# Reworked pipeline tail of the three-layer GCN kernel: split last aggregation and output passes, bn_aggr for the final graph, and DMA issue moved between queues

A Trainium2 kernel in raw Bass, reviewed for correctness before it was run.

## The reference

~~~python
import numpy as np
import jax
import jax.numpy as jnp
def _softmax(x, axis=-1):
    return jax.nn.softmax(x, axis=axis)
def _gelu(x):
    return jax.nn.gelu(x, approximate=True)
def _silu(x):
    return jax.nn.silu(x)
def _sigmoid(x):
    return jax.nn.sigmoid(x)
def _layernorm(x, axis=-1, eps=1e-05):
    m = jnp.mean(x, axis=axis, keepdims=True)
    v = jnp.var(x, axis=axis, keepdims=True)
    return (x - m) / jnp.sqrt(v + eps)
def _scatter_add(tgt, idx, src, axis=0):
    return tgt.at[idx].add(src)
def _segment_sum(src, seg, n):
    return jax.ops.segment_sum(src, seg, n)
kernel_name = 'mk_adj_resnorm_d1_adj_r2_0b89c5'
def setup_inputs(seed: int=0):
    np.random.seed(seed)
    _w = jnp.asarray
    def _rec_inputs():
        import jax
        import jax.numpy as jnp
        _gk = jax.random.key(seed)
        x = -0.0003929 + 0.9999 * jax.random.normal(jax.random.fold_in(_gk, 1), (16, 512, 256), jnp.float32)
        _a = jax.random.bernoulli(jax.random.fold_in(_gk, 2), 0.015625, (16, 512, 512))
        _a = jnp.logical_or(_a, jnp.swapaxes(_a, -1, -2))
        _a = jnp.logical_or(_a, jnp.eye(512, dtype=bool))
        _af = _a.astype(jnp.float32)
        _af = _af * jax.random.uniform(jax.random.fold_in(_gk, 3), (16, 512, 512), jnp.float32, 0.05, 1)
        adj = _af
        return (x, adj)
    x, adj = _rec_inputs()
    def _L0_gnn_setup():
        import jax, jax.numpy as jnp
        import numpy as np
        B, N, F_IN, F_HID, F_OUT = (32, 512, 256, 256, 256)
        def _gcn_layer(x, adj, W, b):
            support = jnp.einsum('bnf,fh->bnh', x, W)
            return jnp.einsum('bnm,bmh->bnh', adj, support) + b
        key = jax.random.key(seed)
        ks = jax.random.split(key, 8)
        def xavier(k, fan_in, fan_out):
            bound = float(np.sqrt(6.0 / (fan_in + fan_out)))
            return jax.random.uniform(k, (fan_in, fan_out), jnp.float32, -bound, bound)
        return {'batch_graph': jax.random.normal(ks[0], (B, N, F_IN), jnp.float32), 'adj': jax.random.uniform(ks[1], (B, N, N), jnp.float32), 'W1': xavier(ks[2], F_IN, F_HID), 'b1': jnp.zeros((F_HID,), jnp.float32), 'W2': xavier(ks[3], F_HID, F_HID), 'b2': jnp.zeros((F_HID,), jnp.float32), 'W3': xavier(ks[4], F_HID, F_OUT), 'b3': jnp.zeros((F_OUT,), jnp.float32)}
    _L0_gnn_all = _L0_gnn_setup()
    _L0_gnn_in = {k: v for k, v in _L0_gnn_all.items() if k in ('W1', 'b1', 'W2', 'b2', 'W3', 'b3')}
    del _L0_gnn_all
    return {'x': x, 'adj': adj, 'L0_gnn_W1': _L0_gnn_in['W1'], 'L0_gnn_b1': _L0_gnn_in['b1'], 'L0_gnn_W2': _L0_gnn_in['W2'], 'L0_gnn_b2': _L0_gnn_in['b2'], 'L0_gnn_W3': _L0_gnn_in['W3'], 'L0_gnn_b3': _L0_gnn_in['b3']}
def reference(x, adj, L0_gnn_W1, L0_gnn_b1, L0_gnn_W2, L0_gnn_b2, L0_gnn_W3, L0_gnn_b3):
    import jax
    import jax.numpy as jnp
    def _L0_gnn_ref(batch_graph, adj, W1, b1, W2, b2, W3, b3):
        import jax, jax.numpy as jnp
        import numpy as np
        B, N, F_IN, F_HID, F_OUT = (32, 512, 256, 256, 256)
        def _gcn_layer(x, adj, W, b):
            support = jnp.einsum('bnf,fh->bnh', x, W)
            return jnp.einsum('bnm,bmh->bnh', adj, support) + b
        x = jax.nn.relu(_gcn_layer(batch_graph, adj, W1, b1))
        x = jax.nn.relu(_gcn_layer(x, adj, W2, b2))
        out = _gcn_layer(x, adj, W3, b3)
        return out
    x = _layernorm(x + _L0_gnn_ref(x, adj, L0_gnn_W1, L0_gnn_b1, L0_gnn_W2, L0_gnn_b2, L0_gnn_W3, L0_gnn_b3), axis=-1)
    return x
_drawn_inputs = setup_inputs
def setup_inputs(seed=0):
    import zlib
    import numpy as np
    out = dict(_drawn_inputs(seed))
    spreads = {'L0_gnn_b1': (0.0, 0.1), 'L0_gnn_b2': (0.0, 0.8), 'L0_gnn_b3': (0.0, 2.0)}
    factors = {}
    for name, (base, spread) in spreads.items():
        noise = np.random.default_rng([zlib.crc32(name.encode()), seed]).standard_normal(out[name].shape)
        drawn = base * np.exp(spread * noise) if base else spread * noise
        out[name] = jnp.asarray(drawn.astype(out[name].dtype))
    for name, factor in factors.items():
        out[name] = (out[name] * factor).astype(out[name].dtype)
    return out
~~~

## The kernel before

This version passed the check below.

~~~python
from contextlib import ExitStack
import concourse.bass as bass
from concourse import mybir
P = 128
SLOTS = 3
SQ = 32
BANK = 512
EPS = 1e-5
WARM_UP = 9
DMA = 16
ALU = mybir.AluOpType
ACT = mybir.ActivationFunctionType
F32 = mybir.dt.float32
F32R = mybir.dt.float32r
def gcn_resnorm(nc, x, adj, W1, b1, W2, b2, W3, b3, out):
    B, N, F = x.shape
    MT = N // P
    FT = F // P
    HALVES = MT * F // BANK
    PER_BANK = MT // HALVES
    assert N == BANK and FT == HALVES == 2 and MT == 4
    ROUNDS = (B - 2) // SLOTS
    LOOPED = ROUNDS * SLOTS
    x_dram = x.rearrange("b (t p) f -> b p t f", p=P)
    adj_dram = adj.rearrange("b (t p) m -> b t p m", p=P)
    QUADS = P // SQ
    squares_dram = adj.rearrange("b (n j) (k a i) -> b a j k n i", j=SQ, a=QUADS, i=SQ)
    out_dram = out.rearrange("b (t p) f -> b p t f", p=P)
    with ExitStack() as ctx:
        def sb(name, shape, dt=F32):
            return ctx.enter_context(nc.sbuf_tensor(name, shape, dt))
        def bank(name):
            return ctx.enter_context(nc.psum_tensor(name, [P, BANK], F32))
        def sem(name):
            return ctx.enter_context(nc.semaphore(name))
        ident = sb("ident", [P, P])
        zeros = sb("zeros", [P, BANK], mybir.dt.bfloat16)
        w_raw = sb("w_raw", [P, 3, FT, F])
        w_hi = sb("w_hi", [P, 3, FT, F], F32R)
        w_lo = sb("w_lo", [P, 3, FT, F], F32R)
        b1_col = sb("b1_col", [P, FT])
        b2_col = sb("b2_col", [P, FT])
        b3_rows = sb("b3_rows", [P, MT, F])
        minus_half = sb("minus_half", [P, PER_BANK])
        adj_raw = [sb(f"adj_raw{s}", [P, MT, N]) for s in range(SLOTS)]
        adjT_hi = [sb(f"adjT_hi{s}", [P, MT, N], F32R) for s in range(SLOTS)]
        adjT_lo = [sb(f"adjT_lo{s}", [P, MT, N], F32R) for s in range(SLOTS)]
        x_rows = [sb(f"x_rows{s}", [P, MT, F]) for s in range(SLOTS)]
        x_hi = sb("x_hi", [P, MT, F], F32R)
        x_lo = sb("x_lo", [P, MT, F], F32R)
        axT_hi = sb("axT_hi", [P, FT, N], F32R)
        axT_lo = sb("axT_lo", [P, FT, N], F32R)
        h1T_hi = sb("h1T_hi", [P, FT, N], F32R)
        h1T_lo = sb("h1T_lo", [P, FT, N], F32R)
        h2T_hi = sb("h2T_hi", [P, FT, N], F32R)
        h2T_lo = sb("h2T_lo", [P, FT, N], F32R)
        s2_hi = sb("s2_hi", [P, MT, F], F32R)
        s2_lo = sb("s2_lo", [P, MT, F], F32R)
        s3_hi = sb("s3_hi", [P, MT, F], F32R)
        s3_lo = sb("s3_lo", [P, MT, F], F32R)
        y = [sb(f"y{s}", [P, MT, F]) for s in range(SLOTS)]
        stats = sb("stats", [P, MT, 6])
        mean_sum = sb("mean_sum", [P, MT])
        mean_gap = sb("mean_gap", [P, MT])
        squares = sb("squares", [P, MT])
        gap_square = sb("gap_square", [P, MT])
        mean = sb("mean", [P, MT])
        var_eps = sb("var_eps", [P, MT])
        rstd = sb("rstd", [P, MT])
        turned = [bank(f"turned{k}") for k in range(2)]
        acc_a = [bank(f"acc_a{k}") for k in range(2)]
        acc_b = [bank(f"acc_b{k}") for k in range(2)]
        acc_c = [bank(f"acc_c{k}") for k in range(2)]
        first_turned = turned + acc_b
        HALF_PARTS = [(i, range(i * PER_BANK, (i + 1) * PER_BANK), acc_c[i]) for i in range(HALVES)]
        LAST_PARTS = [(i, range(i, i + 1), acc) for i, acc in enumerate([acc_c[0], turned[0], turned[1], acc_c[1]])]
        tile_loaded = [sem(f"tile_loaded{t}") for t in range(MT)]
        second_loaded = sem("second_loaded")
        adj_loaded = [sem(f"adj_loaded{s}") for s in range(SLOTS)]
        x_loaded = [sem(f"x_loaded{s}") for s in range(SLOTS)]
        w_loaded = [sem(f"w_loaded{n}") for n in range(3)]
        bias_loaded = sem("bias_loaded")
        stored = [sem(f"stored{s}") for s in range(SLOTS)]
        const_set = sem("const_set")
        ident_ready, zeros_ready = sem("ident_ready"), sem("zeros_ready")
        w_hi_ready, w_lo_ready = sem("w_hi_ready"), sem("w_lo_ready")
        x_hi_ready, x_lo_ready = sem("x_hi_ready"), sem("x_lo_ready")
        x_biased = sem("x_biased")
        squares_turned = sem("squares_turned")
        turn_done = sem("turn_done")
        ax_done, h1_done, s2_done = sem("ax_done"), sem("h1_done"), sem("s2_done")
        h2_done, s3_done, y_done = sem("h2_done"), sem("s3_done"), sem("y_done")
        adjT_hi_ready, adjT_lo_ready = sem("adjT_hi_ready"), sem("adjT_lo_ready")
        ax_hi_ready, ax_lo_ready = sem("ax_hi_ready"), sem("ax_lo_ready")
        h1_hi_ready, h1_lo_ready = sem("h1_hi_ready"), sem("h1_lo_ready")
        s2_hi_ready, s2_lo_ready = sem("s2_hi_ready"), sem("s2_lo_ready")
        h2_hi_ready, h2_lo_ready = sem("h2_hi_ready"), sem("h2_lo_ready")
        s3_hi_ready, s3_lo_ready = sem("s3_hi_ready"), sem("s3_lo_ready")
        h1_relu_done, h2_relu_done = sem("h1_relu_done"), sem("h2_relu_done")
        y_added = sem("y_added")
        stats_done, pair_done = sem("stats_done"), sem("pair_done")
        gap_done, mean_ready, var_ready = sem("gap_done"), sem("mean_ready"), sem("var_ready")
        rstd_ready, y_normed = sem("rstd_ready"), sem("y_normed")
        def graph(r, u):
            return r * SLOTS + u
        def dma_count(r, u):
            return DMA * (r + u // SLOTS + 1)
        block = ctx.enter_context(nc.Block())
        @block.sync
        def _(sp):
            def load_adj(r, u):
                s, c = u % SLOTS, graph(r, u)
                for a in range(QUADS):
                    part = adj_raw[s][a * SQ:(a + 1) * SQ].rearrange("j k (n i) -> j k n i", i=SQ)
                    sp.dma_start(part, squares_dram[c, a]).then_inc(adj_loaded[s], DMA)
            def load_x(r, u):
                sp.dma_start(x_rows[u % SLOTS][:], x_dram[graph(r, u)]).then_inc(x_loaded[u % SLOTS], DMA)
            def load_w(n, w):
                sp.dma_start(w_raw[:, n], w.rearrange("(t p) h -> p t h", p=P)).then_inc(w_loaded[n], DMA)
            def store(r, u, parts):
                s, b = u % SLOTS, graph(r, u)
                for i, tiles, _ in parts:
                    sp.wait_ge(y_normed, 2 * b + i + 1)
                    mine = slice(tiles.start, tiles.stop)
                    sp.dma_start(out_dram[b, :, mine], y[s][:, mine]).then_inc(stored[s], DMA)
            def step(r, u, load):
                b = graph(r, u)
                if load:
                    sp.wait_ge(adjT_hi_ready, MT * (b + 1))
                    load_adj(r, u + SLOTS)
                store(r, u, HALF_PARTS)
                sp.wait_ge(stored[u % SLOTS], 2 * dma_count(r, u))
                if load:
                    load_x(r, u + SLOTS)
            load_x(0, 0)
            for t in range(MT):
                sp.dma_start(adj_raw[0][:, t], adj_dram[0, t]).then_inc(tile_loaded[t], DMA)
            load_w(0, W1)
            load_w(1, W2)
            load_w(2, W3)
            sp.dma_start(adj_raw[1][:], adj_dram[1].rearrange("t p m -> p t m")).then_inc(second_loaded, DMA)
            load_x(0, 1)
            load_adj(0, 2)
            load_x(0, 2)
            with sp.Fori(0, ROUNDS) as r:
                for u in range(SLOTS):
                    step(r, u, True)
            for b in range(LOOPED, B - 1):
                step(0, b, b + SLOTS < B)
            store(0, B - 1, LAST_PARTS)
            sp.wait_ge(stored[(B - 1) % SLOTS], 2 * dma_count(0, B - 1 - SLOTS) + DMA * len(LAST_PARTS))
        @block.gpsimd
        def _(pool):
            def lo_of_x(r, u):
                s, c = u % SLOTS, graph(r, u)
                pool.wait_ge(x_hi_ready, c + 1)
                nc.gpsimd.tensor_tensor(x_lo[:], x_rows[s][:], x_hi[:].bitcast(F32), ALU.subtract
                                        ).then_inc(x_lo_ready, 1)
            def bias_x(r, u):
                s, b = u % SLOTS, graph(r, u)
                pool.wait_ge(x_lo_ready, b + 1)
                nc.gpsimd.tensor_tensor(x_rows[s][:], x_rows[s][:], b3_rows[:], ALU.add).then_inc(x_biased, 1)
            def root(r, u, parts):
                b = graph(r, u)
                for i, tiles, _ in parts:
                    mine = slice(tiles.start, tiles.stop)
                    pool.wait_ge(var_ready, 2 * b + i + 1)
                    nc.gpsimd.tensor_tensor(rstd[:, mine], var_eps[:, mine], minus_half[:, :len(tiles)], ALU.pow
                                            ).then_inc(rstd_ready, 1)
            def step(r, u, split):
                bias_x(r, u)
                if split:
                    lo_of_x(r, u + 2)
                root(r, u, HALF_PARTS)
            nc.gpsimd.memset(ident[:], 0.0).then_inc(const_set, 1)
            nc.gpsimd.memset(minus_half[:], -0.5).then_inc(const_set, 1)
            pool.wait_ge(const_set, 2)
            nc.gpsimd.affine_select(out=ident[:], in_=ident[:], compare_op=ALU.not_equal, fill=1.0, base=0,
                                    pattern=[[-1, P]], channel_multiplier=1).then_inc(ident_ready, 1)
            lo_of_x(0, 0)
            pool.wait_ge(bias_loaded, 3 * DMA)
            lo_of_x(0, 1)
            with pool.Fori(0, ROUNDS) as r:
                for u in range(SLOTS):
                    step(r, u, True)
            for b in range(LOOPED, B - 1):
                step(0, b, b + 2 < B)
            bias_x(0, B - 1)
            root(0, B - 1, LAST_PARTS)
        @block.tensor
        def _(pe):
            def three_passes(acc, st_hi, st_lo, mv_hi, mv_lo, start, stop):
                nc.tensor.matmul(acc, st_hi, mv_hi, start=start, stop=False)
                nc.tensor.matmul(acc, st_hi, mv_lo, start=False, stop=False)
                return nc.tensor.matmul(acc, st_lo, mv_hi, start=False, stop=stop)
            def turn_first():
                for j in range(MT):
                    pe.wait_ge(tile_loaded[j], DMA)
                    for k in range(MT):
                        mm = nc.tensor.transpose(first_turned[k][:, j * P:(j + 1) * P],
                                                 adj_raw[0][:, j, k * P:(k + 1) * P], ident[:])
                        if j == MT - 1:
                            mm.then_inc(turn_done, 1)
            def turn_second(k):
                pe.wait_ge(second_loaded, DMA)
                pe.wait_ge(adjT_lo_ready, MT + k - 1)
                for j in range(MT):
                    mm = nc.tensor.transpose(turned[k % 2][:, j * P:(j + 1) * P],
                                             adj_raw[1][:, j, k * P:(k + 1) * P], ident[:])
                mm.then_inc(turn_done, 1)
            def aggregate(r, u):
                s, c = u % SLOTS, graph(r, u)
                pe.wait_ge(x_lo_ready, c + 1)
                tiles = [slice(f * P, (f + 1) * P) for f in range(FT)]
                for k in range(MT):
                    pe.wait_ge(adjT_hi_ready, MT * c + k + 1)
                    for f in range(FT):
                        nc.tensor.matmul(acc_a[f][:], x_hi[:, k, tiles[f]], adjT_hi[s][:, k],
                                         start=k == 0, stop=False)
                        nc.tensor.matmul(acc_a[f][:], x_lo[:, k, tiles[f]], adjT_hi[s][:, k],
                                         start=False, stop=False)
                    pe.wait_ge(adjT_lo_ready, MT * c + k + 1)
                    for f in range(FT):
                        mm = nc.tensor.matmul(acc_a[f][:], x_hi[:, k, tiles[f]], adjT_lo[s][:, k],
                                              start=False, stop=k == MT - 1)
                        if k == MT - 1:
                            mm.then_inc(ax_done, 1)
            def dense1(r, u):
                c = graph(r, u)
                for h in range(FT):
                    cols = slice(h * P, (h + 1) * P)
                    for k in range(FT):
                        if h == 0:
                            pe.wait_ge(ax_lo_ready, 2 * c + k + 1)
                        mm = three_passes(acc_c[h][:], w_hi[:, 0, k, cols], w_lo[:, 0, k, cols],
                                          axT_hi[:, k], axT_lo[:, k], k == 0, k == FT - 1)
                    mm.then_inc(h1_done, 1)
            def support(acc, hT_hi, hT_lo, layer, lo_ready, done, c):
                for first in range(PER_BANK):
                    pair = range(first, MT, PER_BANK)
                    for k in range(FT):
                        if first == 0:
                            pe.wait_ge(lo_ready, 2 * c + k + 1)
                        for m in pair:
                            cols = slice(m * P, (m + 1) * P)
                            mm = three_passes(acc[m // PER_BANK][:, first * F:(first + 1) * F],
                                              hT_hi[:, k, cols], hT_lo[:, k, cols],
                                              w_hi[:, layer, k], w_lo[:, layer, k], k == 0, k == FT - 1)
                            if first == PER_BANK - 1 and k == FT - 1:
                                mm.then_inc(done, 1)
            def support2(r, u):
                support(acc_b, h1T_hi, h1T_lo, 1, h1_lo_ready, s2_done, graph(r, u))
            def support3(r, u):
                support(acc_a, h2T_hi, h2T_lo, 2, h2_lo_ready, s3_done, graph(r, u))
            def hidden2(r, u):
                s, b = u % SLOTS, graph(r, u)
                for h in range(FT):
                    cols = slice(h * P, (h + 1) * P)
                    for k in range(MT):
                        if h == 0 and k % PER_BANK == 0:
                            pe.wait_ge(s2_lo_ready, 2 * b + (k // PER_BANK) + 1 if k else 2 * b + 2)
                        mm = three_passes(acc_b[h][:], s2_hi[:, k, cols], s2_lo[:, k, cols],
                                          adjT_hi[s][:, k], adjT_lo[s][:, k], k == 0, k == MT - 1)
                    mm.then_inc(h2_done, 1)
            def output(r, u, parts):
                s, b = u % SLOTS, graph(r, u)
                pe.wait_ge(s3_lo_ready, 2 * b + 2)
                for _, tiles, acc in parts:
                    for n in tiles:
                        cols = slice(n * P, (n + 1) * P)
                        at = (n - tiles[0]) * F
                        for k in range(MT):
                            mm = three_passes(acc[:, at:at + F], adjT_hi[s][:, k, cols], adjT_lo[s][:, k, cols],
                                              s3_hi[:, k], s3_lo[:, k], k == 0, k == MT - 1)
                    mm.then_inc(y_done, 1)
            def step(r, u):
                aggregate(r, u + 1)
                hidden2(r, u)
                dense1(r, u + 1)
                support3(r, u)
                support2(r, u + 1)
                output(r, u, HALF_PARTS)
            pe.wait_ge(zeros_ready, 1)
            for _ in range(WARM_UP):
                nc.tensor.matmul(acc_a[0][:], zeros[:, :P], zeros[:], start=True, stop=True)
            pe.wait_ge(ident_ready, 1)
            turn_first()
            aggregate(0, 0)
            turn_second(0)
            turn_second(1)
            pe.wait_ge(w_lo_ready, 1)
            dense1(0, 0)
            pe.wait_ge(w_lo_ready, 3)
            turn_second(2)
            turn_second(3)
            support2(0, 0)
            with pe.Fori(0, ROUNDS) as r:
                for u in range(SLOTS):
                    step(r, u)
            for b in range(LOOPED, B - 2):
                step(0, b)
            aggregate(0, B - 1)
            hidden2(0, B - 2)
            dense1(0, B - 1)
            support3(0, B - 2)
            support2(0, B - 1)
            output(0, B - 2, HALF_PARTS[:1])
            hidden2(0, B - 1)
            output(0, B - 2, HALF_PARTS[1:])
            support3(0, B - 1)
            pe.wait_ge(y_added, 2 * (B - 1))
            output(0, B - 1, LAST_PARTS)
        @block.scalar
        def _(act):
            def hi_of_turn(r, u, k):
                if isinstance(r, int) and u < 2:
                    source = (first_turned if u == 0 else turned * 2)[k]
                    act.wait_ge(turn_done, MT * u + k + 1)
                else:
                    source = turned[k % 2]
                    act.wait_ge(squares_turned, MT * graph(r, u - 2) + k + 1)
                nc.scalar.activation(adjT_hi[u % SLOTS][:, k], source[:], ACT.Copy).then_inc(adjT_hi_ready, 1)
            def hi_of(hi, acc, done, ready, c):
                for half in range(2):
                    act.wait_ge(done, 2 * c + half + 1)
                    nc.scalar.activation(hi[half], acc[half][:], ACT.Copy).then_inc(ready, 1)
            def relu_hi_of(hi, acc, bias, done, relu_done, ready, c):
                for half in range(2):
                    act.wait_ge(done, 2 * c + half + 1)
                    nc.scalar.activation(acc[half][:], acc[half][:], ACT.Relu, bias=bias[:, half:half + 1]
                                         ).then_inc(relu_done, 1)
                    act.wait_ge(relu_done, 2 * c + half + 1)
                    nc.scalar.activation(hi[half], acc[half][:], ACT.Copy).then_inc(ready, 1)
            rows = lambda t: [t[:, k] for k in range(FT)]
            nodes = lambda t: [t[:, h * PER_BANK:(h + 1) * PER_BANK].rearrange("p t f -> p (t f)")
                               for h in range(HALVES)]
            def ax(c):
                hi_of(rows(axT_hi), acc_a, ax_done, ax_hi_ready, c)
            def h1(c):
                relu_hi_of(rows(h1T_hi), acc_c, b1_col, h1_done, h1_relu_done, h1_hi_ready, c)
            def s2(c):
                hi_of(nodes(s2_hi), acc_b, s2_done, s2_hi_ready, c)
            def h2(c):
                relu_hi_of(rows(h2T_hi), acc_b, b2_col, h2_done, h2_relu_done, h2_hi_ready, c)
            def s3(c):
                hi_of(nodes(s3_hi), acc_a, s3_done, s3_hi_ready, c)
            def step(r, u, ahead, turning):
                b = graph(r, u)
                if ahead:
                    ax(b + 1)
                if turning:
                    hi_of_turn(r, u + 2, 0)
                    hi_of_turn(r, u + 2, 1)
                h2(b)
                if ahead:
                    h1(b + 1)
                s3(b)
                if ahead:
                    s2(b + 1)
                if turning:
                    hi_of_turn(r, u + 2, 2)
                    hi_of_turn(r, u + 2, 3)
            act.dma_start(b1_col[:], b1.rearrange("(t p) -> p t", p=P), allow_slow_non_contiguous=True
                          ).then_inc(bias_loaded, DMA)
            act.dma_start(b2_col[:], b2.rearrange("(t p) -> p t", p=P), allow_slow_non_contiguous=True
                          ).then_inc(bias_loaded, DMA)
            act.dma_start(b3_rows[:], b3.partition_broadcast(P).unsqueeze(1).broadcast_to([P, MT, F])
                          ).then_inc(bias_loaded, DMA)
            for k in range(MT):
                hi_of_turn(0, 0, k)
            for n in range(3):
                act.wait_ge(w_loaded[n], DMA)
                nc.scalar.activation(w_hi[:, n], w_raw[:, n], ACT.Copy).then_inc(w_hi_ready, 1)
            act.wait_ge(bias_loaded, 3 * DMA)
            ax(0)
            hi_of_turn(0, 1, 0)
            hi_of_turn(0, 1, 1)
            h1(0)
            hi_of_turn(0, 1, 2)
            hi_of_turn(0, 1, 3)
            s2(0)
            with act.Fori(0, ROUNDS) as r:
                for u in range(SLOTS):
                    step(r, u, True, True)
            for b in range(LOOPED, B):
                step(0, b, b + 1 < B, b + 2 < B)
        @block.vector
        def _(dve):
            def turn(r, u, k):
                s = u % SLOTS
                if k == 0:
                    dve.wait_ge(adj_loaded[s], QUADS * dma_count(r, u - 2))
                nc.vector.transpose(turned[k % 2][:], adj_raw[s][:, k]).then_inc(squares_turned, 1)
            def lo_of_turn(r, u, k):
                s, c = u % SLOTS, graph(r, u)
                source = first_turned[k] if isinstance(c, int) and c == 0 else turned[k % 2]
                dve.wait_ge(adjT_hi_ready, MT * c + k + 1)
                nc.vector.tensor_tensor(adjT_lo[s][:, k], source[:], adjT_hi[s][:, k].bitcast(F32),
                                        ALU.subtract).then_inc(adjT_lo_ready, 1)
            def turn_pair(r, u, k):
                for each in (turn, lo_of_turn):
                    each(r, u, k)
                    each(r, u, k + 1)
            def lo_of(lo, acc, hi, hi_ready, lo_ready, c):
                for half in range(2):
                    dve.wait_ge(hi_ready, 2 * c + half + 1)
                    nc.vector.tensor_tensor(lo[half], acc[half][:], hi[half].bitcast(F32), ALU.subtract
                                            ).then_inc(lo_ready, 1)
            rows = lambda t: [t[:, k] for k in range(FT)]
            nodes = lambda t: [t[:, h * PER_BANK:(h + 1) * PER_BANK].rearrange("p t f -> p (t f)")
                               for h in range(HALVES)]
            def ax(c):
                lo_of(rows(axT_lo), acc_a, rows(axT_hi), ax_hi_ready, ax_lo_ready, c)
            def h1(c):
                lo_of(rows(h1T_lo), acc_c, rows(h1T_hi), h1_hi_ready, h1_lo_ready, c)
            def s2(c):
                lo_of(nodes(s2_lo), acc_b, nodes(s2_hi), s2_hi_ready, s2_lo_ready, c)
            def h2(c):
                lo_of(rows(h2T_lo), acc_b, rows(h2T_hi), h2_hi_ready, h2_lo_ready, c)
            def s3(c):
                lo_of(nodes(s3_lo), acc_a, nodes(s3_hi), s3_hi_ready, s3_lo_ready, c)
            def hi_of_x(r, u):
                s, c = u % SLOTS, graph(r, u)
                dve.wait_ge(x_loaded[s], dma_count(r, u))
                if u > 0:
                    dve.wait_ge(ax_done, 2 * c)
                nc.vector.tensor_copy(x_hi[:], x_rows[s][:]).then_inc(x_hi_ready, 1)
            def add(r, u, parts):
                s, b = u % SLOTS, graph(r, u)
                for i, tiles, acc in parts:
                    mine = slice(tiles.start, tiles.stop)
                    dve.wait_ge(y_done, 2 * b + i + 1)
                    nc.vector.tensor_tensor(y[s][:, mine].rearrange("p t f -> p (t f)"), acc[:, :len(tiles) * F],
                                            x_rows[s][:, mine].rearrange("p t f -> p (t f)"), ALU.add
                                            ).then_inc(y_added, 1)
                    dve.wait_ge(y_added, 2 * b + i + 1)
                    for n in tiles:
                        nc.vector.bn_stats(stats[:, n], y[s][:, n]).then_inc(stats_done, 1)
                    dve.wait_ge(stats_done, MT * b + tiles.stop)
                    even, odd = stats[:, mine, 1], stats[:, mine, 4]
                    nc.vector.tensor_tensor(mean_gap[:, mine], even, odd, ALU.subtract).then_inc(pair_done, 1)
                    nc.vector.tensor_tensor(mean_sum[:, mine], even, odd, ALU.add).then_inc(pair_done, 1)
                    nc.vector.scalar_tensor_tensor(squares[:, mine], stats[:, mine, 2], F * EPS,
                                                   stats[:, mine, 5], ALU.add, ALU.add).then_inc(pair_done, 1)
                    dve.wait_ge(pair_done, 6 * b + 3 * i + 3)
                    nc.vector.scalar_tensor_tensor(gap_square[:, mine], mean_gap[:, mine], 0.25,
                                                   mean_gap[:, mine], ALU.mult, ALU.mult).then_inc(gap_done, 1)
                    nc.vector.tensor_scalar(mean[:, mine], mean_sum[:, mine], 0.5, None, ALU.mult
                                            ).then_inc(mean_ready, 1)
                    dve.wait_ge(gap_done, 2 * b + i + 1)
                    nc.vector.scalar_tensor_tensor(var_eps[:, mine], squares[:, mine], 1.0 / F,
                                                   gap_square[:, mine], ALU.mult, ALU.add
                                                   ).then_inc(var_ready, 1)
            def scale(r, u, parts):
                s, b = u % SLOTS, graph(r, u)
                for i, tiles, _ in parts:
                    dve.wait_ge(mean_ready, 2 * b + i + 1)
                    dve.wait_ge(rstd_ready, 2 * b + i + 1)
                    for n in tiles:
                        last = nc.vector.tensor_scalar(y[s][:, n], y[s][:, n], mean[:, n:n + 1],
                                                       rstd[:, n:n + 1], ALU.subtract, ALU.mult)
                    last.then_inc(y_normed, 1)
            def step(r, u, turning):
                b = graph(r, u)
                ax(b + 1)
                if turning:
                    turn_pair(r, u + 2, 0)
                h2(b)
                h1(b + 1)
                if turning:
                    hi_of_x(r, u + 2)
                s3(b)
                s2(b + 1)
                if turning:
                    turn_pair(r, u + 2, 2)
                dve.wait_ge(x_biased, b + 1)
                add(r, u, HALF_PARTS)
                scale(r, u, HALF_PARTS)
            nc.vector.memset(zeros[:], 0.0).then_inc(zeros_ready, 1)
            hi_of_x(0, 0)
            for k in range(MT):
                lo_of_turn(0, 0, k)
            for n in range(3):
                dve.wait_ge(w_hi_ready, n + 1)
                nc.vector.tensor_tensor(w_lo[:, n], w_raw[:, n], w_hi[:, n].bitcast(F32), ALU.subtract
                                        ).then_inc(w_lo_ready, 1)
            ax(0)
            lo_of_turn(0, 1, 0)
            lo_of_turn(0, 1, 1)
            hi_of_x(0, 1)
            h1(0)
            lo_of_turn(0, 1, 2)
            lo_of_turn(0, 1, 3)
            s2(0)
            with dve.Fori(0, ROUNDS) as r:
                for u in range(SLOTS):
                    step(r, u, True)
            for b in range(LOOPED, B - 2):
                step(0, b, True)
            ax(B - 1)
            h2(B - 2)
            h1(B - 1)
            s3(B - 2)
            s2(B - 1)
            dve.wait_ge(x_biased, B - 1)
            for b in (B - 2, B - 1):
                dve.wait_ge(stored[b % SLOTS], 2 * dma_count(0, b - SLOTS))
            add(0, B - 2, HALF_PARTS[:1])
            h2(B - 1)
            add(0, B - 2, HALF_PARTS[1:])
            s3(B - 1)
            scale(0, B - 2, HALF_PARTS)
            dve.wait_ge(x_biased, B)
            add(0, B - 1, LAST_PARTS[:3])
            scale(0, B - 1, LAST_PARTS[:2])
            add(0, B - 1, LAST_PARTS[3:])
            scale(0, B - 1, LAST_PARTS[2:])
def kernel(x, adj, L0_gnn_W1, L0_gnn_b1, L0_gnn_W2, L0_gnn_b2, L0_gnn_W3, L0_gnn_b3):
    import numpy as np
    import concourse.bacc as bacc
    from concourse.bass_utils import run_bass_kernel_spmd
    nc = bacc.Bacc("TRN2", target_bir_lowering=False, num_devices=1)
    inputs = {"x": x, "adj": adj, "W1": L0_gnn_W1, "b1": L0_gnn_b1, "W2": L0_gnn_W2, "b2": L0_gnn_b2,
              "W3": L0_gnn_W3, "b3": L0_gnn_b3}
    arrays, args = {}, []
    for name, value in inputs.items():
        a = np.ascontiguousarray(value)
        arrays[f"in_{name}"] = a
        args.append(nc.dram_tensor(f"in_{name}", a.shape, mybir.dt.from_np(a.dtype), kind="ExternalInput").ap())
    args.append(nc.dram_tensor("out_y", x.shape, F32, kind="ExternalOutput").ap())
    gcn_resnorm(nc, *args)
    result = run_bass_kernel_spmd(nc, [arrays], core_ids=[0])
    return result.results[0]["out_y"]
~~~

## The change

The change shortens the start and the tail of the pipeline. The final k step of `aggregate` finishes one bank before starting the other, and the last graph's third layer is issued in an order that lets the ScalarE and VectorE evacuations overlap with matmuls. The last graph takes mean and variance from one `bn_aggr` per node tile instead of the hand-written pair combination. Its last tile is stored from the Activation queue, and the bias loads are issued after the first four adjacency copies.

~~~diff
--- before.py
+++ after.py
@@ -64,8 +64,9 @@
         mean_gap = sb("mean_gap", [P, MT])
         squares = sb("squares", [P, MT])
         gap_square = sb("gap_square", [P, MT])
         mean = sb("mean", [P, MT])
+        mean_var = sb("mean_var", [P, MT, 2])
         var_eps = sb("var_eps", [P, MT])
         rstd = sb("rstd", [P, MT])
         turned = [bank(f"turned{k}") for k in range(2)]
         acc_a = [bank(f"acc_a{k}") for k in range(2)]
@@ -146,9 +147,9 @@
                 for u in range(SLOTS):
                     step(r, u, True)
             for b in range(LOOPED, B - 1):
                 step(0, b, b + SLOTS < B)
-            store(0, B - 1, LAST_PARTS)
+            store(0, B - 1, LAST_PARTS[:-1])
             sp.wait_ge(stored[(B - 1) % SLOTS], 2 * dma_count(0, B - 1 - SLOTS) + DMA * len(LAST_PARTS))
         @block.gpsimd
         def _(pool):
             def lo_of_x(r, u):
@@ -210,22 +211,23 @@
                 mm.then_inc(turn_done, 1)
             def aggregate(r, u):
                 s, c = u % SLOTS, graph(r, u)
                 pe.wait_ge(x_lo_ready, c + 1)
-                tiles = [slice(f * P, (f + 1) * P) for f in range(FT)]
                 for k in range(MT):
+                    x_k = [(x_hi[:, k, f * P:(f + 1) * P], x_lo[:, k, f * P:(f + 1) * P]) for f in range(FT)]
                     pe.wait_ge(adjT_hi_ready, MT * c + k + 1)
-                    for f in range(FT):
-                        nc.tensor.matmul(acc_a[f][:], x_hi[:, k, tiles[f]], adjT_hi[s][:, k],
-                                         start=k == 0, stop=False)
-                        nc.tensor.matmul(acc_a[f][:], x_lo[:, k, tiles[f]], adjT_hi[s][:, k],
-                                         start=False, stop=False)
-                    pe.wait_ge(adjT_lo_ready, MT * c + k + 1)
-                    for f in range(FT):
-                        mm = nc.tensor.matmul(acc_a[f][:], x_hi[:, k, tiles[f]], adjT_lo[s][:, k],
-                                              start=False, stop=k == MT - 1)
-                        if k == MT - 1:
-                            mm.then_inc(ax_done, 1)
+                    if k < MT - 1:
+                        for acc, (hi, lo) in zip(acc_a, x_k):
+                            nc.tensor.matmul(acc[:], hi, adjT_hi[s][:, k], start=k == 0, stop=False)
+                            nc.tensor.matmul(acc[:], lo, adjT_hi[s][:, k], start=False, stop=False)
+                        pe.wait_ge(adjT_lo_ready, MT * c + k + 1)
+                        for acc, (hi, lo) in zip(acc_a, x_k):
+                            nc.tensor.matmul(acc[:], hi, adjT_lo[s][:, k], start=False, stop=False)
+                    else:
+                        pe.wait_ge(adjT_lo_ready, MT * c + k + 1)
+                        for acc, (hi, lo) in zip(acc_a, x_k):
+                            three_passes(acc[:], hi, lo, adjT_hi[s][:, k], adjT_lo[s][:, k], False, True
+                                         ).then_inc(ax_done, 1)
             def dense1(r, u):
                 c = graph(r, u)
                 for h in range(FT):
                     cols = slice(h * P, (h + 1) * P)
@@ -234,25 +236,24 @@
                             pe.wait_ge(ax_lo_ready, 2 * c + k + 1)
                         mm = three_passes(acc_c[h][:], w_hi[:, 0, k, cols], w_lo[:, 0, k, cols],
                                           axT_hi[:, k], axT_lo[:, k], k == 0, k == FT - 1)
                     mm.then_inc(h1_done, 1)
-            def support(acc, hT_hi, hT_lo, layer, lo_ready, done, c):
-                for first in range(PER_BANK):
-                    pair = range(first, MT, PER_BANK)
+            def support(acc, hT_hi, hT_lo, layer, lo_ready, done, c, groups):
+                for group in groups:
                     for k in range(FT):
-                        if first == 0:
+                        if group is groups[0]:
                             pe.wait_ge(lo_ready, 2 * c + k + 1)
-                        for m in pair:
+                        for m in group:
                             cols = slice(m * P, (m + 1) * P)
-                            mm = three_passes(acc[m // PER_BANK][:, first * F:(first + 1) * F],
-                                              hT_hi[:, k, cols], hT_lo[:, k, cols],
+                            half, at = m // PER_BANK, m % PER_BANK * F
+                            mm = three_passes(acc[half][:, at:at + F], hT_hi[:, k, cols], hT_lo[:, k, cols],
                                               w_hi[:, layer, k], w_lo[:, layer, k], k == 0, k == FT - 1)
-                            if first == PER_BANK - 1 and k == FT - 1:
+                            if k == FT - 1 and m % PER_BANK == PER_BANK - 1:
                                 mm.then_inc(done, 1)
             def support2(r, u):
-                support(acc_b, h1T_hi, h1T_lo, 1, h1_lo_ready, s2_done, graph(r, u))
-            def support3(r, u):
-                support(acc_a, h2T_hi, h2T_lo, 2, h2_lo_ready, s3_done, graph(r, u))
+                support(acc_b, h1T_hi, h1T_lo, 1, h1_lo_ready, s2_done, graph(r, u), SPREAD)
+            def support3(r, u, groups):
+                support(acc_a, h2T_hi, h2T_lo, 2, h2_lo_ready, s3_done, graph(r, u), groups)
             def hidden2(r, u):
                 s, b = u % SLOTS, graph(r, u)
                 for h in range(FT):
                     cols = slice(h * P, (h + 1) * P)
@@ -261,8 +262,10 @@
                             pe.wait_ge(s2_lo_ready, 2 * b + (k // PER_BANK) + 1 if k else 2 * b + 2)
                         mm = three_passes(acc_b[h][:], s2_hi[:, k, cols], s2_lo[:, k, cols],
                                           adjT_hi[s][:, k], adjT_lo[s][:, k], k == 0, k == MT - 1)
                     mm.then_inc(h2_done, 1)
+            SPREAD = [range(i, MT, PER_BANK) for i in range(PER_BANK)]
+            SINGLE = [[m] for m in range(MT)]
             def output(r, u, parts):
                 s, b = u % SLOTS, graph(r, u)
                 pe.wait_ge(s3_lo_ready, 2 * b + 2)
                 for _, tiles, acc in parts:
@@ -272,13 +275,26 @@
                         for k in range(MT):
                             mm = three_passes(acc[:, at:at + F], adjT_hi[s][:, k, cols], adjT_lo[s][:, k, cols],
                                               s3_hi[:, k], s3_lo[:, k], k == 0, k == MT - 1)
                     mm.then_inc(y_done, 1)
+            def output_last():
+                s = (B - 1) % SLOTS
+                for ks, tiles in ((range(PER_BANK), range(2)), (range(PER_BANK, MT), range(2)),
+                                  (range(MT), range(2, 3)), (range(MT), range(3, 4))):
+                    pe.wait_ge(s3_lo_ready, 2 * (B - 1) + ks[-1] // PER_BANK + 1)
+                    for n in tiles:
+                        cols = slice(n * P, (n + 1) * P)
+                        for k in ks:
+                            mm = three_passes(LAST_PARTS[n][2][:, :F], adjT_hi[s][:, k, cols],
+                                              adjT_lo[s][:, k, cols], s3_hi[:, k], s3_lo[:, k],
+                                              k == 0, k == MT - 1)
+                        if ks[-1] == MT - 1:
+                            mm.then_inc(y_done, 1)
             def step(r, u):
                 aggregate(r, u + 1)
                 hidden2(r, u)
                 dense1(r, u + 1)
-                support3(r, u)
+                support3(r, u, SPREAD)
                 support2(r, u + 1)
                 output(r, u, HALF_PARTS)
             pe.wait_ge(zeros_ready, 1)
             for _ in range(WARM_UP):
@@ -301,16 +317,16 @@
                 step(0, b)
             aggregate(0, B - 1)
             hidden2(0, B - 2)
             dense1(0, B - 1)
-            support3(0, B - 2)
+            support3(0, B - 2, SPREAD)
             support2(0, B - 1)
             output(0, B - 2, HALF_PARTS[:1])
             hidden2(0, B - 1)
             output(0, B - 2, HALF_PARTS[1:])
-            support3(0, B - 1)
+            support3(0, B - 1, SINGLE)
             pe.wait_ge(y_added, 2 * (B - 1))
-            output(0, B - 1, LAST_PARTS)
+            output_last()
         @block.scalar
         def _(act):
             def hi_of_turn(r, u, k):
                 if isinstance(r, int) and u < 2:
@@ -359,16 +375,16 @@
                     s2(b + 1)
                 if turning:
                     hi_of_turn(r, u + 2, 2)
                     hi_of_turn(r, u + 2, 3)
+            for k in range(MT):
+                hi_of_turn(0, 0, k)
             act.dma_start(b1_col[:], b1.rearrange("(t p) -> p t", p=P), allow_slow_non_contiguous=True
                           ).then_inc(bias_loaded, DMA)
             act.dma_start(b2_col[:], b2.rearrange("(t p) -> p t", p=P), allow_slow_non_contiguous=True
                           ).then_inc(bias_loaded, DMA)
             act.dma_start(b3_rows[:], b3.partition_broadcast(P).unsqueeze(1).broadcast_to([P, MT, F])
                           ).then_inc(bias_loaded, DMA)
-            for k in range(MT):
-                hi_of_turn(0, 0, k)
             for n in range(3):
                 act.wait_ge(w_loaded[n], DMA)
                 nc.scalar.activation(w_hi[:, n], w_raw[:, n], ACT.Copy).then_inc(w_hi_ready, 1)
             act.wait_ge(bias_loaded, 3 * DMA)
@@ -383,8 +399,13 @@
                 for u in range(SLOTS):
                     step(r, u, True, True)
             for b in range(LOOPED, B):
                 step(0, b, b + 1 < B, b + 2 < B)
+            i, tiles, _ = LAST_PARTS[-1]
+            mine = slice(tiles.start, tiles.stop)
+            act.wait_ge(y_normed, 2 * (B - 1) + i + 1)
+            act.dma_start(out_dram[B - 1, :, mine], y[(B - 1) % SLOTS][:, mine]
+                          ).then_inc(stored[(B - 1) % SLOTS], DMA)
         @block.vector
         def _(dve):
             def turn(r, u, k):
                 s = u % SLOTS
@@ -450,9 +471,22 @@
                     dve.wait_ge(gap_done, 2 * b + i + 1)
                     nc.vector.scalar_tensor_tensor(var_eps[:, mine], squares[:, mine], 1.0 / F,
                                                    gap_square[:, mine], ALU.mult, ALU.add
                                                    ).then_inc(var_ready, 1)
-            def scale(r, u, parts):
+            def add_last(parts):
+                s, b = (B - 1) % SLOTS, B - 1
+                for i, tiles, acc in parts:
+                    n = tiles[0]
+                    dve.wait_ge(y_done, 2 * b + i + 1)
+                    nc.vector.tensor_tensor(y[s][:, n], acc[:, :F], x_rows[s][:, n], ALU.add).then_inc(y_added, 1)
+                    dve.wait_ge(y_added, 2 * b + i + 1)
+                    nc.vector.bn_stats(stats[:, n], y[s][:, n]).then_inc(stats_done, 1)
+                    dve.wait_ge(stats_done, MT * b + n + 1)
+                    nc.vector.bn_aggr(mean_var[:, n], stats[:, n]).then_inc(mean_ready, 1)
+                    dve.wait_ge(mean_ready, 2 * b + i + 1)
+                    nc.vector.tensor_scalar(var_eps[:, n:n + 1], mean_var[:, n, 1:2], EPS, None, ALU.add
+                                            ).then_inc(var_ready, 1)
+            def scale(r, u, parts, mean):
                 s, b = u % SLOTS, graph(r, u)
                 for i, tiles, _ in parts:
                     dve.wait_ge(mean_ready, 2 * b + i + 1)
                     dve.wait_ge(rstd_ready, 2 * b + i + 1)
@@ -474,9 +508,9 @@
                 if turning:
                     turn_pair(r, u + 2, 2)
                 dve.wait_ge(x_biased, b + 1)
                 add(r, u, HALF_PARTS)
-                scale(r, u, HALF_PARTS)
+                scale(r, u, HALF_PARTS, mean)
             nc.vector.memset(zeros[:], 0.0).then_inc(zeros_ready, 1)
             hi_of_x(0, 0)
             for k in range(MT):
                 lo_of_turn(0, 0, k)
@@ -508,14 +542,15 @@
             add(0, B - 2, HALF_PARTS[:1])
             h2(B - 1)
             add(0, B - 2, HALF_PARTS[1:])
             s3(B - 1)
-            scale(0, B - 2, HALF_PARTS)
+            scale(0, B - 2, HALF_PARTS, mean)
             dve.wait_ge(x_biased, B)
-            add(0, B - 1, LAST_PARTS[:3])
-            scale(0, B - 1, LAST_PARTS[:2])
-            add(0, B - 1, LAST_PARTS[3:])
-            scale(0, B - 1, LAST_PARTS[2:])
+            last_mean = mean_var[:, :, 0]
+            add_last(LAST_PARTS[:3])
+            scale(0, B - 1, LAST_PARTS[:2], last_mean)
+            add_last(LAST_PARTS[3:])
+            scale(0, B - 1, LAST_PARTS[2:], last_mean)
 def kernel(x, adj, L0_gnn_W1, L0_gnn_b1, L0_gnn_W2, L0_gnn_b2, L0_gnn_W3, L0_gnn_b3):
     import numpy as np
     import concourse.bacc as bacc
     from concourse.bass_utils import run_bass_kernel_spmd
~~~

## The check

The check is the build for the chip, then a run in the instruction-level simulator with its race detector on. The run must end, and the outputs must be finite and agree with the reference within bounds. The ways it can end:

A. it passes
B. a data race: two accesses to the same memory (SBUF, PSUM or DRAM) that nothing orders, a PSUM bank conflict among them
C. a semaphore race: a wait that different increments can meet, or an increment or clear that is not ordered with a wait and can change what the wait sees
D. deadlock or hang: instructions wait on each other for ever, whether the build finds the cycle, the simulator stops, or the run times out
E. NaN or inf turns up in an output or on the way
F. wrong values: finite, but they differ from the reference by more than the check allows
G. a read of memory that was never written or still holds another tile's data, or an access out of bounds
H. the build refuses the kernel: no space, an operand or instruction that the hardware rules do not allow, or a check of the builder such as low-precision accumulation
I. the chip stops the program with an error

## The review, before the run

The numbers are B=16, MT=4, FT=2, PER_BANK=2 and SLOTS=3. The loop covers graphs 0–11, and graph 15 uses slot 0.

**Final store.** `stored[0]` now receives increments from DMAs of two queues.
- Graphs 0, 3, 6, 9 and 12 give 5·2·16 = 160. Three SP stores and one Activation store add 64.
- SP waits for 160 + 64 = 224, which is every increment, so no subset can satisfy it.
- The earlier waits for 160 are SP's in step 12 and DVE's before `add(0, B - 2, ...)`. SP's wait precedes `load_x(0, 15)`, on which all of graph 15's stores depend. DVE's wait precedes the scaling that raises `y_normed`.
- Activation waits for `y_normed` ≥ 30+3+1 = 34, the last increment. Its increment is therefore ordered after both older waits. The output slices are disjoint.

**aggregate.** The products are unchanged.
- Only k=0 starts a group, and only the third pass at k=3 stops it.
- `ax_done` still rises twice, acc_a[0] first. ScalarE may read acc_a[0] while PE writes acc_a[1], which is another bank.
- `hi_of_x` waits for `2 * c`, so the last matmul that reads x_hi or x_lo has finished.
- Waiting earlier for `adjT_lo_ready` adds no cycle, because that subtraction does not depend on these matmuls.

**support.**
- SPREAD reproduces the old order (0,2), (1,3).
- SINGLE completes m=0, 1, 2, 3 in turn. `m % PER_BANK == PER_BANK - 1` fires at m=1 and m=3, when acc_a[0] and then acc_a[1] are complete.
- The start for m=1 clears its bank's bits only after m=0 has ended.
- `group is groups[0]` waits for both halves of h2 before the later groups.
- acc_a is free because `output(0, B - 2, ...)` already waited for `s3_lo_ready` 30.

**output_last.** This is the place that deserves the least trust.
- The waits are 31, 32, 32, 32. The first pass reads only s3 k=0,1, which is half 0, while half 1 may still be being written to disjoint columns.
- Tiles 0 and 1 hold open groups in acc_c[0] and turned[0]. These are separate banks, so neither start clears the other's `has_written` bits. The PSUM page of the Trainium skill gives one bank by the written quadrants as the cleared region.
- k=2,3 resume with start false. `y_done` then rises 31 to 34 in tile order, matching `2 * b + i + 1`.
- `y_added` ≥ 30 proves that DVE has read both acc_c banks for graph 14. By DVE order, the turned banks are free too.

**add_last.**
- `y_added` reaches 31–34, `stats_done` 61–64, `mean_ready` 31–34 and `var_ready` 31–34. Each equals its wait.
- Every same-engine read after write has a wait: y before bn_stats, stats before bn_aggr, mean_var before var_eps.
- var_eps from graph 14 is finished with, because `scale(0, B - 2, ...)` waits for `rstd_ready` 30 first.
- gap_done and pair_done are not raised for graph 15, and nothing waits for them afterwards.

**bn_aggr numerics.** The old code used fields 1 and 4 as means and 2 and 5 as count times variance. Aggregating one six-value record yields mean and population variance, as the reference needs. EPS is added afterwards, and pow −0.5 is unchanged. `last_mean[:, n:n+1]` is a [P,1] fp32 view at element 2n; slicing an AP is already done elsewhere, and rstd shares the dtype.

**Startup.** The bias DMAs now follow `hi_of_turn(0, 0, k)`, which needs only PE's `turn_first`. That depends on the identity, the zeros and the tile loads. The pool builds the identity and runs `lo_of_x(0, 0)` before its `bias_loaded` wait, so no cycle appears. b1_col, b2_col and b3_rows are used only after all 48 counts.

**Space.** About 171 KB per partition of SBUF and eight PSUM banks; mean_var adds 32 bytes.

The residual risk is a builder objection to bn_aggr's two-dimensional operands or to the strided scalar, or a detector objection to `stored[0]` being raised from two queues.

A 0.88, B 0.03, C 0.03, D 0.01, E 0.005, F 0.015, G 0.005, H 0.02, I 0.005.

Forecast: A

## The result

The version passed the check.

## Which parts matter

Each of these was run through the same check:

- the change without its part at lines 369 to 387 (from `for k in range(MT):`) of the kernel before: failed with a data race ("PsumBankConflict: PSUM bank conflict (core 0): Activation READ(turned0) and the earlier DVE READ(turned0) both use PSUM bank 0, partitions 0-31, and nothing orders them: the earlier instruction is DVE instruction #3 and engine Activation is only synchronized with DVE instructions through #1. Two engines may not access one 2048-byte PSUM bank within the same 32-partition quadrant at the same time, reads included and whether or not their bytes overlap (here partitions 0-127 on DVE and 0-127 on Activation): the bank is one single-ported RAM per partition an")
- the change without its part at lines 454 to 517 (from `def scale(r, u, parts):`) of the kernel before: passed the check

## Why

The version passed the build and the simulator with its race detector. The two runs with a part left out decide less than they seem to, so each place is taken with the line that holds it.

**The four first copies and the bank `turned0`.** The change adds `for k in range(MT): hi_of_turn(0, 0, k)` before the bias DMAs and deletes it after them. The run without lines 369 to 387 restores the deleted loop and drops the Activation store. Line 369 is the deleted loop; the added loop sits earlier and stays. ScalarE then runs the four copies twice.

The second set's `turn_done` waits are already met, so nothing holds it behind VectorE. The report names an Activation read of `turned0` against DVE instruction #3, with Activation synchronised only through #1. Counting from one, VectorE issues the memset, `hi_of_x(0, 0)` and then `lo_of_turn(0, 0, 0)`, which reads `turned0`. The duplicated loop fits this report, though no separate run isolates it.

In the passing version ScalarE reads first. VectorE follows through `dve.wait_ge(adjT_hi_ready, MT * c + k + 1)`, and `turn_second` waits for `adjT_lo_ready` before the bank is written again. The failed run therefore does not show that the earlier position of the copies is needed; the kernel before passed with them after the DMAs.

**The final store.** `store(0, B - 1, LAST_PARTS[:-1])` issues three stores and ScalarE issues the fourth. Graphs 0, 3, 6, 9 and 12 raise `stored[0]` to 160, and the last four stores bring it to 224, the value SP waits for. With three stores the count would stop at 208. The run above also lacked the fourth store, but the race was reported first, so that hang is not shown.

**Open groups in `output_last`.** Tiles 0 and 1 run k=0,1 for both, then k=2,3 for both, so two groups are open together. `LAST_PARTS` puts them in `acc_c[0]` and `turned[0]`. The PSUM page of the Trainium skill says a starting matmul clears the written-bits of the whole bank in the quadrants it writes. In two halves of one bank, tile 1's start would make tile 0's k=2 overwrite its k=0,1 sum (not run).

The first pass waits for `s3_lo_ready` 31 and reads half 0 only; the others wait for 32. Waiting for 31 everywhere would let k=2,3 read `s3_lo` unordered with VectorE's write (not run). `pe.wait_ge(y_added, 2 * (B - 1))` orders the reuse of `acc_c` after graph 14's reads.

**`support` and `aggregate`.** With `SINGLE`, `s3_done` rises after m=1 and m=3, when one bank is whole. In `aggregate`, each bank's three last passes end in one `ax_done`, and `acc_a[0]` can be read while `acc_a[1]` is written.

**`add_last`.** The run without lines 454 to 517 uses the old `add` and `scale` with the new matmul order and store, and it passes. Both forms of the statistics are therefore good within the bounds, and the rest does not depend on `bn_aggr`. The new form holds because each step waits on the one before: `y_added`, `stats_done`, `mean_ready`, `var_ready`. `EPS` is added once.

Not settled: how close the outputs come to the bounds, whether either form is more accurate, and whether any part is faster.

## On a chip

The pass gives no time on a chip and does not show that `ALU.pow` or `bn_aggr` round there as in the simulator; nothing shown settles either. The DMA page of the Trainium skill warns that DMAs in flight sharing one semaphore can mix partial counts; by the code, SP's last wait takes the full 224.

## The review in hindsight

The forecast was right. What decided it was working each wait out in numbers, above all the 160 + 64 = 224 on `stored[0]` and the separate banks of tiles 0 and 1 in `output_last`. The pass agrees with the finding that nothing waits for `gap_done` or `pair_done` after graph 14. The run that keeps the old statistics still raises both, so it shows only that the rest does not need `bn_aggr`.

One item was left thin. Under "Startup" the review looked for a cycle and for the 48 bias counts, but never wrote down what orders ScalarE's and VectorE's reads of the `turned` banks. That order rests on `adjT_hi_ready` in `lo_of_turn` and on the copies being issued once. It is the order that the run without lines 369 to 387 loses. The conclusion did not suffer, since the version issues the loop once.

## What to carry to other kernels

When a change moves a block that reads PSUM, check that it now runs as often as intended and that waits, its own or the other engine's, still order it against every other engine on that bank, readers included: two unordered reads of one bank failed above. When a run lacks part of a change, work out which code that run really contained before drawing a conclusion; half a move can duplicate the block or drop it. When accumulation groups are left open and resumed, count the banks, since a starting matmul clears the written-bits of its whole bank in the quadrants it writes.
